# A change to a kernel

A Trainium2 kernel in Tile for eight cores. Each change is traced through the code before it is run; then its result is given, and at the end why.

## The inputs

From the reference program:

~~~python
kernel_name = 'mk_flamingo_gated_d1_seqx_r4_0bcec6'
~~~

The reference program's inputs, by name, type and shape, before any split over the cores:

~~~text
x: bfloat16 [2, 512, 1024]
ctx_4096: bfloat16 [2, 1024, 1024]
g_xattn: bfloat16 [1]
g_ffn: bfloat16 [1]
L0_xattn_x1_scale: bfloat16 [1]
L0_xattn_x1_zp: bfloat16 [1]
L0_xattn_x2_scale: bfloat16 [1]
L0_xattn_x2_zp: bfloat16 [1]
L0_ffn_W_base: bfloat16 [1024, 1024]
L0_ffn_b_base: bfloat16 [1024]
L0_ffn_W_gate: bfloat16 [8, 1024]
L0_ffn_W_thr: bfloat16 [1024]
L0_ffn_b_thr: bfloat16 [1]
L0_ffn_A_w: bfloat16 [8, 16, 1024]
L0_ffn_B_w: bfloat16 [8, 1024, 16]
~~~

## The kernel

This version passes the check below.

~~~python
import concourse.bass as bass
import concourse.tile as tile
from concourse import mybir
from concourse.masks import make_identity
from concourse.kernels.custom_comms.mesh import tile_mesh_allgather_device
F32 = mybir.dt.float32
BF = mybir.dt.bfloat16
U8 = mybir.dt.uint8
ALU = mybir.AluOpType
ACT = mybir.ActivationFunctionType
AX = mybir.AxisListType
def input_shard_spec():
    return {
        "x": ("core_a", ("core_b", "hbm"), None),
        "ctx_4096": ("core_a", None, None),
    }
def kernel(tc, ins, outs):
    nc = tc.nc
    x, ctx = ins["x"], ins["ctx_4096"]
    W, b = ins["L0_ffn_W_base"], ins["L0_ffn_b_base"]
    Wg, Wt, bt = ins["L0_ffn_W_gate"], ins["L0_ffn_W_thr"], ins["L0_ffn_b_thr"]
    A, B = ins["L0_ffn_A_w"], ins["L0_ffn_B_w"]
    out = outs[0]
    D = 1024
    with (
        tc.tile_pool(name="sb", bufs=1) as sb,
        tc.tile_pool(name="ps", bufs=2, space=bass.MemoryType.PSUM) as ps,
        tc.tile_pool(name="pa", bufs=1, space=bass.MemoryType.PSUM) as pa,
    ):
        ident = sb.tile([128, 128], BF, name="ident")
        make_identity(nc, ident[:])
        scal = sb.tile([128, 7], BF, name="scal")
        for i, n in enumerate(["g_xattn", "g_ffn", "L0_xattn_x1_scale", "L0_xattn_x1_zp", "L0_xattn_x2_scale",
                               "L0_xattn_x2_zp", "L0_ffn_b_thr"]):
            nc.gpsimd.dma_start(out=scal[:, i:i + 1], in_=ins[n][:].unsqueeze(0).to_broadcast([128, 1]))
        xt = sb.tile([128, D], BF, name="xt")
        nc.sync.dma_start(out=xt[:], in_=x[0, :, :])
        ctxt = sb.tile([128, 8, D], BF, name="ctxt")
        for k in range(8):
            nc.sync.dma_start(out=ctxt[:, k, :], in_=ctx[0, k * 128:(k + 1) * 128, :])
        Wt_ = sb.tile([128, 8, D], BF, name="Wt_")
        for k in range(8):
            nc.scalar.dma_start(out=Wt_[:, k, :], in_=W[k * 128:(k + 1) * 128, :])
        At = sb.tile([128, D], BF, name="At")
        nc.scalar.dma_start(out=At[:], in_=A[:, :, :].rearrange("e r d -> (e r) d"))
        Gt = sb.tile([9, D], BF, name="Gt")
        nc.scalar.dma_start(out=Gt[0:8, :], in_=Wg[:, :])
        nc.scalar.dma_start(out=Gt[8:9, :], in_=Wt[:].unsqueeze(0))
        Bt = sb.tile([128, 8, 128], BF, name="Bt")
        for e in range(8):
            nc.gpsimd.dma_start(out=Bt[:, :, e * 16:(e + 1) * 16], in_=B[e, :, :].rearrange("(c p) r -> p c r", p=128))
        bb = sb.tile([128, D], BF, name="bb")
        nc.gpsimd.dma_start(out=bb[:], in_=b[:].unsqueeze(0).to_broadcast([128, D]))
        sc = sb.tile([128, 16], F32, name="sc")
        nc.vector.tensor_copy(out=sc[:, 0:7], in_=scal[:])
        nc.vector.reciprocal(out=sc[:, 7:8], in_=sc[:, 2:3])
        nc.vector.reciprocal(out=sc[:, 8:9], in_=sc[:, 4:5])
        nc.scalar.activation(out=sc[:, 9:11], in_=sc[:, 0:2], func=ACT.Tanh)
        nc.vector.scalar_tensor_tensor(out=sc[:, 11:12], in0=sc[:, 2:3], scalar=sc[:, 4:5], in1=sc[:, 9:10],
                                       op0=ALU.mult, op1=ALU.mult)
        nc.vector.tensor_scalar(out=sc[:, 12:13], in0=sc[:, 6:7], scalar1=0.5, scalar2=None, op0=ALU.mult)
        half = sb.tile([128, 1], F32, name="half")
        nc.gpsimd.memset(half[:], -0.5)
        def ln_stats(src, name):
            st = sb.tile([128, 2, 6], F32, name="st" + name)
            for h in range(2):
                nc.vector.bn_stats(out=st[:, h, :], in_=src[:, h * 512:(h + 1) * 512])
            mv = sb.tile([128, 4], F32, name="mv" + name)
            nc.vector.bn_aggr(out=mv[:, 0:2], in_=st[:].rearrange("p a b -> p (a b)"))
            nc.vector.tensor_scalar_add(out=mv[:, 2:3], in0=mv[:, 1:2], scalar1=1e-5)
            nc.gpsimd.tensor_tensor(out=mv[:, 2:3], in0=mv[:, 2:3], in1=half[:], op=ALU.pow)
            return mv
        mv = ln_stats(xt, "a")
        qs = sb.tile([128, 2], F32, name="qs")
        nc.vector.tensor_tensor(out=qs[:, 0:1], in0=mv[:, 2:3], in1=sc[:, 7:8], op=ALU.mult)
        nc.vector.scalar_tensor_tensor(out=qs[:, 1:2], in0=mv[:, 0:1], scalar=qs[:, 0:1], in1=sc[:, 3:4],
                                       op0=ALU.mult, op1=ALU.subtract)
        nc.vector.tensor_scalar_mul(out=qs[:, 1:2], in0=qs[:, 1:2], scalar1=-1.0)
        u1 = sb.tile([128, D], U8, name="u1")
        nc.scalar.activation(out=u1[:], in_=xt[:], func=ACT.Identity, scale=qs[:, 0:1], bias=qs[:, 1:2])
        q1 = sb.tile([128, D], BF, name="q1")
        nc.vector.tensor_scalar(out=q1[:], in0=u1[:], scalar1=sc[:, 3:4], scalar2=None, op0=ALU.subtract)
        def transp(src, dst, name, rows=128):
            p = ps.tile([128, 8, 128], BF, name="tp")
            for j in range(8):
                nc.tensor.transpose(p[:, j, 0:rows], src[:, j * 128:(j + 1) * 128], ident[0:rows, 0:rows])
            nc.vector.tensor_copy(out=dst, in_=p[:, :, 0:rows])
        q1T = sb.tile([128, 8, 128], BF, name="q1T")
        transp(q1, q1T[:], "q1")
        u2 = sb.tile([128, 8, D], U8, name="u2")
        q2 = sb.tile([128, 8, D], BF, name="q2")
        P = pa.tile([128, D], F32, name="P")
        for k in range(8):
            nc.scalar.activation(out=u2[:, k, :], in_=ctxt[:, k, :], func=ACT.Identity, scale=sc[:, 8:9], bias=sc[:, 5:6])
            nc.vector.tensor_scalar(out=q2[:, k, :], in0=u2[:, k, :], scalar1=sc[:, 5:6], scalar2=None, op0=ALU.subtract)
            for h in range(2):
                nc.tensor.matmul(P[:, h * 512:(h + 1) * 512], q1T[:, k, :], q2[:, k, h * 512:(h + 1) * 512],
                                 start=(k == 0), stop=(k == 7))
        x1 = sb.tile([128, D], F32, name="x1")
        nc.vector.scalar_tensor_tensor(out=x1[:], in0=P[:], scalar=sc[:, 11:12], in1=xt[:], op0=ALU.mult, op1=ALU.add)
        mv2 = ln_stats(x1, "b")
        xn = sb.tile([128, D], BF, name="xn")
        nc.vector.tensor_scalar(out=xn[:], in0=x1[:], scalar1=mv2[:, 0:1], scalar2=mv2[:, 2:3],
                                op0=ALU.subtract, op1=ALU.mult)
        xnT = sb.tile([128, 8, 128], BF, name="xnT")
        transp(xn, xnT[:], "xn")
        WT = sb.tile([128, 8, D], BF, name="WT")
        for k in range(8):
            transp(Wt_[:, k, :], WT[:, :, k * 128:(k + 1) * 128], "W")
        AT = sb.tile([128, 8, 137], BF, name="AT")
        transp(At, AT[:, :, 0:128], "A")
        transp(Gt, AT[:, :, 128:137], "G", rows=9)
        BT = sb.tile([128, D], BF, name="BT")
        transp(Bt[:].rearrange("p c n -> p (c n)"), BT[:].rearrange("p (c n) -> p c n", c=8), "B")
        H = pa.tile([128, 137], F32, name="H")
        for k in range(8):
            nc.tensor.matmul(H[:], xnT[:, k, :], AT[:, k, :], start=(k == 0), stop=(k == 7))
        gt = sb.tile([128, 32], F32, name="gt")
        mx = sb.tile([128, 8], F32, name="mx")
        nc.vector.reduce_max(out=mx[:, 0:1], in_=H[:, 128:136], axis=AX.X)
        nc.vector.tensor_scalar_mul(out=mx[:, 0:1], in0=mx[:, 0:1], scalar1=-1.0)
        nc.scalar.activation(out=gt[:, 0:8], in_=H[:, 128:136], func=ACT.Exp, bias=mx[:, 0:1], accum_out=mx[:, 1:2])
        nc.scalar.activation(out=mx[:, 2:3], in_=H[:, 136:137], func=ACT.Tanh, scale=0.5, bias=sc[:, 12:13])
        nc.vector.tensor_scalar(out=mx[:, 2:3], in0=mx[:, 2:3], scalar1=0.0625, scalar2=0.0625, op0=ALU.mult, op1=ALU.add)
        nc.vector.reciprocal(out=mx[:, 4:5], in_=mx[:, 1:2])
        nc.vector.tensor_scalar(out=gt[:, 8:16], in0=gt[:, 0:8], scalar1=mx[:, 4:5], scalar2=mx[:, 2:3],
                                op0=ALU.mult, op1=ALU.subtract)
        nc.vector.tensor_scalar(out=gt[:, 8:16], in0=gt[:, 8:16], scalar1=0.0, scalar2=None, op0=ALU.max)
        nc.vector.reduce_sum(out=mx[:, 5:6], in_=gt[:, 8:16], axis=AX.X)
        nc.vector.tensor_scalar(out=mx[:, 6:7], in0=mx[:, 5:6], scalar1=0.0, scalar2=None, op0=ALU.is_equal)
        nc.vector.tensor_add(out=mx[:, 5:6], in0=mx[:, 5:6], in1=mx[:, 6:7])
        nc.vector.reciprocal(out=mx[:, 7:8], in_=mx[:, 5:6])
        nc.vector.tensor_scalar(out=gt[:, 16:24], in0=gt[:, 8:16], scalar1=mx[:, 7:8], scalar2=2.0,
                                op0=ALU.mult, op1=ALU.mult)
        hw = sb.tile([128, 8, 16], BF, name="hw")
        nc.vector.tensor_tensor(out=hw[:], in0=H[:, 0:128].rearrange("p (e r) -> p e r", e=8),
                                in1=gt[:, 16:24].unsqueeze(2).to_broadcast([128, 8, 16]), op=ALU.mult)
        hp = ps.tile([128, 8, 128], BF, name="tp")
        nc.tensor.transpose(hp[:, 0, :], hw[:].rearrange("p e r -> p (e r)"), ident[:])
        hwT = sb.tile([128, 128], BF, name="hwT")
        nc.vector.tensor_copy(out=hwT[:], in_=hp[:, 0, :])
        Y = pa.tile([128, D], F32, name="Y")
        for h in range(2):
            s = slice(h * 512, (h + 1) * 512)
            for k in range(8):
                nc.tensor.matmul(Y[:, s], xnT[:, k, :], WT[:, k, s], start=(k == 0), stop=False)
            nc.tensor.matmul(Y[:, s], hwT[:], BT[:, s], start=False, stop=True)
        x1b = sb.tile([128, D], F32, name="x1b")
        nc.vector.scalar_tensor_tensor(out=x1b[:], in0=bb[:], scalar=sc[:, 10:11], in1=x1[:], op0=ALU.mult, op1=ALU.add)
        mine = sb.tile([128, D], BF, name="mine")
        nc.vector.scalar_tensor_tensor(out=mine[:], in0=Y[:], scalar=sc[:, 10:11], in1=x1b[:], op0=ALU.mult, op1=ALU.add)
        every = sb.tile([128, 8, D], BF, name="every")
        tile_mesh_allgather_device(tc, every[:], mine[:], "R p f -> S p R f", replica_groups=[list(range(8))])
        of = out[:, :, :].rearrange("b (s p) d -> p (b s) d", p=128)
        for r in range(8):
            eng = nc.sync if r % 2 == 0 else nc.scalar
            eng.dma_start(out=of[:, r, :], in_=every[:, r, :])
~~~

## The check

Each version is built for the chip and then run in the instruction-level simulator with its race detector on. The run must end, and the outputs must be finite and agree with the reference within bounds. A version can fail by a data race, a semaphore race, a deadlock, NaN or inf, wrong values, a read of memory that it has not written, or a refusal by the build. The simulator fills memory that was never written with NaN and refuses most reads of bytes that still belong to an earlier tile. Tile gives a tile its slot at its first write; tiles of one tag take their slots in the order in which the code first writes them, while other ready work may be reordered; a deadlock over slots is found when the kernel is built. The race detector takes semaphore waits and drains, with what follows from them, as order. Queue order serves between TensorE's matmuls and transposes, except in the row-tile case below; on another engine it does not order a compute instruction's write after an earlier compute instruction's read, whatever the distance. It also counts as data races, when nothing orders them, two engines on one PSUM bank and 32-partition quadrant, reads included; two matmuls from different row tiles of one tiling mode into one bank and quadrant; and two Pool instructions in which different Q7 cores both read or both write the same 16 partitions, the cores being counted from each operand's start partition. A wait on an engine's compute instruction covers its earlier compute instructions. Most reads of SBUF or PSUM bytes last written under another tensor's name are refused, padding included.

## Change 1, to the kernel above

~~~diff
--- before.py
+++ after.py
@@ -2,23 +2,31 @@
 import concourse.tile as tile
 from concourse import mybir
 from concourse.masks import make_identity
-from concourse.kernels.custom_comms.mesh import tile_mesh_allgather_device
+from concourse.libnrt import (PhysicalAddress, logical_to_physical_core_id, get_dma_mask_from_physical)
 F32 = mybir.dt.float32
 BF = mybir.dt.bfloat16
 U8 = mybir.dt.uint8
 ALU = mybir.AluOpType
 ACT = mybir.ActivationFunctionType
 AX = mybir.AxisListType
+POOL = mybir.EngineType.Pool
 def input_shard_spec():
     return {
         "x": ("core_a", ("core_b", "hbm"), None),
-        "ctx_4096": ("core_a", None, None),
+        "ctx_4096": ("core_a", None, "hbm"),
+        "L0_ffn_W_base": ("hbm", None),
+        "L0_ffn_b_base": ("hbm",),
+        "L0_ffn_B_w": (None, "hbm", None),
     }
+def peers(arm):
+    base = arm.logical - arm.logical % 8
+    return arm.logical % 8, [PhysicalAddress.from_phys(logical_to_physical_core_id(base + r, arm.node_id_4))
+                             for r in range(8)]
 def kernel(tc, ins, outs):
     nc = tc.nc
     x, ctx = ins["x"], ins["ctx_4096"]
     W, b = ins["L0_ffn_W_base"], ins["L0_ffn_b_base"]
-    Wg, Wt, bt = ins["L0_ffn_W_gate"], ins["L0_ffn_W_thr"], ins["L0_ffn_b_thr"]
+    Wg, Wt = ins["L0_ffn_W_gate"], ins["L0_ffn_W_thr"]
     A, B = ins["L0_ffn_A_w"], ins["L0_ffn_B_w"]
     out = outs[0]
     D = 1024
@@ -27,131 +35,263 @@
         tc.tile_pool(name="ps", bufs=2, space=bass.MemoryType.PSUM) as ps,
         tc.tile_pool(name="pa", bufs=1, space=bass.MemoryType.PSUM) as pa,
     ):
+        xt = sb.tile([128, D], BF, name="xt")
+        for h in range(2):
+            nc.sync.dma_start(out=xt[:, h * 512:(h + 1) * 512], in_=x[0, :, h * 512:(h + 1) * 512])
+        scal = sb.tile([128, 7], BF, name="scal")
+        for i, n in enumerate(["L0_xattn_x2_scale", "L0_xattn_x2_zp", "L0_xattn_x1_scale", "L0_xattn_x1_zp",
+                               "g_xattn", "g_ffn", "L0_ffn_b_thr"]):
+            nc.scalar.dma_start(out=scal[:, i:i + 1], in_=ins[n][:].unsqueeze(0).to_broadcast([128, 1]))
+        ctxt = sb.tile([128, 8, 512], BF, name="ctxt")
+        for k in range(4):
+            nc.sync.dma_start(out=ctxt[:, 2 * k:2 * k + 2, :],
+                              in_=ctx[0, k * 256:(k + 1) * 256, :].rearrange("(c p) d -> p c d", p=128))
+        pid = nc.sync.partition_id()
+        offs = [(pid % 2) * 512, 512 - (pid % 2) * 512]
+        At = sb.tile([128, D], BF, name="At")
+        Gt = sb.tile([9, D], BF, name="Gt")
+        Wn = sb.tile([128, 2, 4, 512], BF, name="Wn")
+        Bt = sb.tile([128, 8, 64], BF, name="Bt")
+        row = sb.tile([2, 512], BF, name="row")
+        for h in range(2):
+            sl, src = slice(h * 512, (h + 1) * 512), bass.ds(offs[h], 512)
+            nc.sync.dma_start(out=At[:, sl], in_=A[:, :, src].rearrange("e r d -> (e r) d"))
+            nc.sync.dma_start(out=Gt[0:8, sl], in_=Wg[:, src])
+            nc.sync.dma_start(out=Gt[8:9, sl], in_=Wt[src].unsqueeze(0))
+        for h in range(2):
+            src = bass.ds(offs[h], 512)
+            nc.sync.dma_start(out=Wn[:, h, :, :], in_=W[:, src].rearrange("(c p) d -> p c d", p=128))
+        nc.sync.dma_start(out=Bt[:], in_=B[:, :, :].rearrange("e (p c) r -> p e (c r)", c=4))
+        nc.sync.dma_start(out=row[1:2, :], in_=b[:].unsqueeze(0))
+        half = sb.tile([128, 2], F32, name="half")
+        nc.gpsimd.memset(half[:], -0.5)
         ident = sb.tile([128, 128], BF, name="ident")
         make_identity(nc, ident[:])
-        scal = sb.tile([128, 7], BF, name="scal")
-        for i, n in enumerate(["g_xattn", "g_ffn", "L0_xattn_x1_scale", "L0_xattn_x1_zp", "L0_xattn_x2_scale",
-                               "L0_xattn_x2_zp", "L0_ffn_b_thr"]):
-            nc.gpsimd.dma_start(out=scal[:, i:i + 1], in_=ins[n][:].unsqueeze(0).to_broadcast([128, 1]))
-        xt = sb.tile([128, D], BF, name="xt")
-        nc.sync.dma_start(out=xt[:], in_=x[0, :, :])
-        ctxt = sb.tile([128, 8, D], BF, name="ctxt")
-        for k in range(8):
-            nc.sync.dma_start(out=ctxt[:, k, :], in_=ctx[0, k * 128:(k + 1) * 128, :])
-        Wt_ = sb.tile([128, 8, D], BF, name="Wt_")
-        for k in range(8):
-            nc.scalar.dma_start(out=Wt_[:, k, :], in_=W[k * 128:(k + 1) * 128, :])
-        At = sb.tile([128, D], BF, name="At")
-        nc.scalar.dma_start(out=At[:], in_=A[:, :, :].rearrange("e r d -> (e r) d"))
-        Gt = sb.tile([9, D], BF, name="Gt")
-        nc.scalar.dma_start(out=Gt[0:8, :], in_=Wg[:, :])
-        nc.scalar.dma_start(out=Gt[8:9, :], in_=Wt[:].unsqueeze(0))
-        Bt = sb.tile([128, 8, 128], BF, name="Bt")
-        for e in range(8):
-            nc.gpsimd.dma_start(out=Bt[:, :, e * 16:(e + 1) * 16], in_=B[e, :, :].rearrange("(c p) r -> p c r", p=128))
-        bb = sb.tile([128, D], BF, name="bb")
-        nc.gpsimd.dma_start(out=bb[:], in_=b[:].unsqueeze(0).to_broadcast([128, D]))
+        ones = sb.tile([128, 128], BF, name="ones")
+        nc.gpsimd.memset(ones[:], 1.0)
+        AT = sb.tile([128, 8, 138], BF, name="AT")
+        nc.gpsimd.memset(AT[:, :, 137:138], 1.0)
         sc = sb.tile([128, 16], F32, name="sc")
-        nc.vector.tensor_copy(out=sc[:, 0:7], in_=scal[:])
-        nc.vector.reciprocal(out=sc[:, 7:8], in_=sc[:, 2:3])
-        nc.vector.reciprocal(out=sc[:, 8:9], in_=sc[:, 4:5])
-        nc.scalar.activation(out=sc[:, 9:11], in_=sc[:, 0:2], func=ACT.Tanh)
-        nc.vector.scalar_tensor_tensor(out=sc[:, 11:12], in0=sc[:, 2:3], scalar=sc[:, 4:5], in1=sc[:, 9:10],
+        dummy = sb.tile([128, 1], F32, name="dummy")
+        nc.scalar.activation(out=dummy[:], in_=half[:, 0:1], func=ACT.Tanh)
+        nc.vector.tensor_copy(out=sc[:, 0:2], in_=scal[:, 0:2])
+        nc.vector.reciprocal(out=sc[:, 7:8], in_=sc[:, 0:1])
+        nc.vector.tensor_copy(out=sc[:, 2:4], in_=scal[:, 2:4])
+        nc.vector.reciprocal(out=sc[:, 8:9], in_=sc[:, 2:3])
+        nc.scalar.activation(out=sc[:, 9:10], in_=scal[:, 4:5], func=ACT.Tanh)
+        nc.vector.scalar_tensor_tensor(out=sc[:, 11:12], in0=sc[:, 2:3], scalar=sc[:, 0:1], in1=sc[:, 9:10],
                                        op0=ALU.mult, op1=ALU.mult)
-        nc.vector.tensor_scalar(out=sc[:, 12:13], in0=sc[:, 6:7], scalar1=0.5, scalar2=None, op0=ALU.mult)
-        half = sb.tile([128, 1], F32, name="half")
-        nc.gpsimd.memset(half[:], -0.5)
-        def ln_stats(src, name):
-            st = sb.tile([128, 2, 6], F32, name="st" + name)
+        xo = [sb.tile([128, 512], BF, name=f"xo{s}") for s in range(2)]
+        q1T = [sb.tile([128, 8, 128], BF, name=f"q1T{s}") for s in range(2)]
+        x1 = [[sb.tile([128, 4, 128], BF, name=f"x1_{s}{h}") for h in range(2)] for s in range(2)]
+        om = [sb.tile([128, 512], BF, name=f"om{s}") for s in range(2)]
+        ev = [[sb.tile([128, 512], BF, name=f"ev{s}{r}") for r in range(8)] for s in range(2)]
+        shared = [xo[0], xo[1], q1T[1], x1[0][1], x1[1][1], *ev[0][1:], *ev[1][1:]]
+        with tc.collective(replica_groups=[list(range(8))], shared_outs=[t[:] for t in shared], sems=18) as cc:
+            sx, sq, s10, s11 = cc.sems[0:4]
+            so = [[None] + list(cc.sems[4 + 7 * s:11 + 7 * s]) for s in range(2)]
+            def send(arm_pa, me, dst, out_ap, in_ap, sem):
+                cc.remote_dma(out_ap, in_ap, remote_sem=sem, pid=arm_pa[dst].pnc, routing_id=arm_pa[dst].rid,
+                              dma_engine_mask=get_dma_mask_from_physical(arm_pa[me].phys, arm_pa[dst].phys))
+            for arm in tc.SwitchCoreId([POOL], n=512):
+                me, pp = peers(arm)
+                h = me % 2
+                send(pp, me, me ^ 1, xo[1][:], xt[:, (1 - h) * 512:(2 - h) * 512], sx)
+                send(pp, me, me, xo[0][:], xt[:, h * 512:(h + 1) * 512], sx)
+            cc.wait_inc(sx, 32, acquire=[xo[0][:], xo[1][:]])
+            st = sb.tile([128, 2, 6], F32, name="st")
             for h in range(2):
-                nc.vector.bn_stats(out=st[:, h, :], in_=src[:, h * 512:(h + 1) * 512])
-            mv = sb.tile([128, 4], F32, name="mv" + name)
+                nc.vector.bn_stats(out=st[:, h, :], in_=xt[:, h * 512:(h + 1) * 512])
+            mv = sb.tile([128, 6], F32, name="mv")
             nc.vector.bn_aggr(out=mv[:, 0:2], in_=st[:].rearrange("p a b -> p (a b)"))
             nc.vector.tensor_scalar_add(out=mv[:, 2:3], in0=mv[:, 1:2], scalar1=1e-5)
-            nc.gpsimd.tensor_tensor(out=mv[:, 2:3], in0=mv[:, 2:3], in1=half[:], op=ALU.pow)
-            return mv
-        mv = ln_stats(xt, "a")
-        qs = sb.tile([128, 2], F32, name="qs")
-        nc.vector.tensor_tensor(out=qs[:, 0:1], in0=mv[:, 2:3], in1=sc[:, 7:8], op=ALU.mult)
-        nc.vector.scalar_tensor_tensor(out=qs[:, 1:2], in0=mv[:, 0:1], scalar=qs[:, 0:1], in1=sc[:, 3:4],
-                                       op0=ALU.mult, op1=ALU.subtract)
-        nc.vector.tensor_scalar_mul(out=qs[:, 1:2], in0=qs[:, 1:2], scalar1=-1.0)
-        u1 = sb.tile([128, D], U8, name="u1")
-        nc.scalar.activation(out=u1[:], in_=xt[:], func=ACT.Identity, scale=qs[:, 0:1], bias=qs[:, 1:2])
-        q1 = sb.tile([128, D], BF, name="q1")
-        nc.vector.tensor_scalar(out=q1[:], in0=u1[:], scalar1=sc[:, 3:4], scalar2=None, op0=ALU.subtract)
-        def transp(src, dst, name, rows=128):
-            p = ps.tile([128, 8, 128], BF, name="tp")
+            nc.gpsimd.tensor_tensor(out=mv[:, 3:4], in0=mv[:, 2:3], in1=half[:, 0:1], op=ALU.pow)
+            nc.vector.tensor_tensor(out=mv[:, 4:5], in0=mv[:, 3:4], in1=sc[:, 8:9], op=ALU.mult)
+            nc.vector.scalar_tensor_tensor(out=mv[:, 5:6], in0=mv[:, 0:1], scalar=mv[:, 4:5], in1=sc[:, 3:4],
+                                           op0=ALU.mult, op1=ALU.subtract)
+            u1 = sb.tile([128, D], U8, name="u1")
+            q1 = sb.tile([128, D], BF, name="q1")
+            nc.vector.tensor_scalar(out=u1[:], in0=xt[:], scalar1=mv[:, 4:5], scalar2=mv[:, 5:6],
+                                    op0=ALU.mult, op1=ALU.subtract)
+            nc.vector.tensor_scalar(out=q1[:], in0=u1[:], scalar1=sc[:, 3:4], scalar2=sc[:, 11:12],
+                                    op0=ALU.subtract, op1=ALU.mult)
+            tq = ps.tile([128, 8, 128], BF, name="tp")
             for j in range(8):
-                nc.tensor.transpose(p[:, j, 0:rows], src[:, j * 128:(j + 1) * 128], ident[0:rows, 0:rows])
-            nc.vector.tensor_copy(out=dst, in_=p[:, :, 0:rows])
-        q1T = sb.tile([128, 8, 128], BF, name="q1T")
-        transp(q1, q1T[:], "q1")
-        u2 = sb.tile([128, 8, D], U8, name="u2")
-        q2 = sb.tile([128, 8, D], BF, name="q2")
-        P = pa.tile([128, D], F32, name="P")
-        for k in range(8):
-            nc.scalar.activation(out=u2[:, k, :], in_=ctxt[:, k, :], func=ACT.Identity, scale=sc[:, 8:9], bias=sc[:, 5:6])
-            nc.vector.tensor_scalar(out=q2[:, k, :], in0=u2[:, k, :], scalar1=sc[:, 5:6], scalar2=None, op0=ALU.subtract)
-            for h in range(2):
-                nc.tensor.matmul(P[:, h * 512:(h + 1) * 512], q1T[:, k, :], q2[:, k, h * 512:(h + 1) * 512],
-                                 start=(k == 0), stop=(k == 7))
-        x1 = sb.tile([128, D], F32, name="x1")
-        nc.vector.scalar_tensor_tensor(out=x1[:], in0=P[:], scalar=sc[:, 11:12], in1=xt[:], op0=ALU.mult, op1=ALU.add)
-        mv2 = ln_stats(x1, "b")
-        xn = sb.tile([128, D], BF, name="xn")
-        nc.vector.tensor_scalar(out=xn[:], in0=x1[:], scalar1=mv2[:, 0:1], scalar2=mv2[:, 2:3],
-                                op0=ALU.subtract, op1=ALU.mult)
-        xnT = sb.tile([128, 8, 128], BF, name="xnT")
-        transp(xn, xnT[:], "xn")
-        WT = sb.tile([128, 8, D], BF, name="WT")
-        for k in range(8):
-            transp(Wt_[:, k, :], WT[:, :, k * 128:(k + 1) * 128], "W")
-        AT = sb.tile([128, 8, 137], BF, name="AT")
-        transp(At, AT[:, :, 0:128], "A")
-        transp(Gt, AT[:, :, 128:137], "G", rows=9)
-        BT = sb.tile([128, D], BF, name="BT")
-        transp(Bt[:].rearrange("p c n -> p (c n)"), BT[:].rearrange("p (c n) -> p c n", c=8), "B")
-        H = pa.tile([128, 137], F32, name="H")
-        for k in range(8):
-            nc.tensor.matmul(H[:], xnT[:, k, :], AT[:, k, :], start=(k == 0), stop=(k == 7))
-        gt = sb.tile([128, 32], F32, name="gt")
-        mx = sb.tile([128, 8], F32, name="mx")
-        nc.vector.reduce_max(out=mx[:, 0:1], in_=H[:, 128:136], axis=AX.X)
-        nc.vector.tensor_scalar_mul(out=mx[:, 0:1], in0=mx[:, 0:1], scalar1=-1.0)
-        nc.scalar.activation(out=gt[:, 0:8], in_=H[:, 128:136], func=ACT.Exp, bias=mx[:, 0:1], accum_out=mx[:, 1:2])
-        nc.scalar.activation(out=mx[:, 2:3], in_=H[:, 136:137], func=ACT.Tanh, scale=0.5, bias=sc[:, 12:13])
-        nc.vector.tensor_scalar(out=mx[:, 2:3], in0=mx[:, 2:3], scalar1=0.0625, scalar2=0.0625, op0=ALU.mult, op1=ALU.add)
-        nc.vector.reciprocal(out=mx[:, 4:5], in_=mx[:, 1:2])
-        nc.vector.tensor_scalar(out=gt[:, 8:16], in0=gt[:, 0:8], scalar1=mx[:, 4:5], scalar2=mx[:, 2:3],
-                                op0=ALU.mult, op1=ALU.subtract)
-        nc.vector.tensor_scalar(out=gt[:, 8:16], in0=gt[:, 8:16], scalar1=0.0, scalar2=None, op0=ALU.max)
-        nc.vector.reduce_sum(out=mx[:, 5:6], in_=gt[:, 8:16], axis=AX.X)
-        nc.vector.tensor_scalar(out=mx[:, 6:7], in0=mx[:, 5:6], scalar1=0.0, scalar2=None, op0=ALU.is_equal)
-        nc.vector.tensor_add(out=mx[:, 5:6], in0=mx[:, 5:6], in1=mx[:, 6:7])
-        nc.vector.reciprocal(out=mx[:, 7:8], in_=mx[:, 5:6])
-        nc.vector.tensor_scalar(out=gt[:, 16:24], in0=gt[:, 8:16], scalar1=mx[:, 7:8], scalar2=2.0,
-                                op0=ALU.mult, op1=ALU.mult)
-        hw = sb.tile([128, 8, 16], BF, name="hw")
-        nc.vector.tensor_tensor(out=hw[:], in0=H[:, 0:128].rearrange("p (e r) -> p e r", e=8),
-                                in1=gt[:, 16:24].unsqueeze(2).to_broadcast([128, 8, 16]), op=ALU.mult)
-        hp = ps.tile([128, 8, 128], BF, name="tp")
-        nc.tensor.transpose(hp[:, 0, :], hw[:].rearrange("p e r -> p (e r)"), ident[:])
-        hwT = sb.tile([128, 128], BF, name="hwT")
-        nc.vector.tensor_copy(out=hwT[:], in_=hp[:, 0, :])
-        Y = pa.tile([128, D], F32, name="Y")
-        for h in range(2):
-            s = slice(h * 512, (h + 1) * 512)
+                nc.tensor.transpose(tq[:, j, :], q1[:, j * 128:(j + 1) * 128], ident[:])
+            nc.vector.tensor_copy(out=q1T[0][:], in_=tq[:])
+            for arm in tc.SwitchCoreId([POOL], n=512):
+                me, pp = peers(arm)
+                send(pp, me, me ^ 1, q1T[1][:], q1T[0][:], sq)
+            cc.wait_inc(sq, 16, acquire=[q1T[1][:]])
+            u2 = sb.tile([128, 8, 512], U8, name="u2")
+            q2 = sb.tile([128, 8, 512], BF, name="q2")
             for k in range(8):
-                nc.tensor.matmul(Y[:, s], xnT[:, k, :], WT[:, k, s], start=(k == 0), stop=False)
-            nc.tensor.matmul(Y[:, s], hwT[:], BT[:, s], start=False, stop=True)
-        x1b = sb.tile([128, D], F32, name="x1b")
-        nc.vector.scalar_tensor_tensor(out=x1b[:], in0=bb[:], scalar=sc[:, 10:11], in1=x1[:], op0=ALU.mult, op1=ALU.add)
-        mine = sb.tile([128, D], BF, name="mine")
-        nc.vector.scalar_tensor_tensor(out=mine[:], in0=Y[:], scalar=sc[:, 10:11], in1=x1b[:], op0=ALU.mult, op1=ALU.add)
-        every = sb.tile([128, 8, D], BF, name="every")
-        tile_mesh_allgather_device(tc, every[:], mine[:], "R p f -> S p R f", replica_groups=[list(range(8))])
+                if k in (1, 4, 7):
+                    nc.gpsimd.tensor_scalar(out=u2[:, k, :], in0=ctxt[:, k, :], scalar1=sc[:, 7:8], scalar2=sc[:, 1:2],
+                                            op0=ALU.mult, op1=ALU.add)
+                else:
+                    nc.scalar.activation(out=u2[:, k, :], in_=ctxt[:, k, :], func=ACT.Identity,
+                                         scale=sc[:, 7:8], bias=sc[:, 1:2])
+                nc.vector.tensor_scalar(out=q2[:, k, :], in0=u2[:, k, :], scalar1=sc[:, 1:2], scalar2=None,
+                                        op0=ALU.subtract)
+            P = [pa.tile([128, 4, 128], F32, name=f"P{s}") for s in range(2)]
+            def mm1(s):
+                n = 0
+                for k in range(8):
+                    for m in range(4):
+                        nc.tensor.matmul(P[s][:, m, :], q2[:, k, m * 128:(m + 1) * 128], q1T[s][:, k, :],
+                                         start=(n == 0), stop=False, skip_group_check=True)
+                        n += 1
+                for m in range(4):
+                    nc.tensor.matmul(P[s][:, m, :], xo[s][:, m * 128:(m + 1) * 128], ident[:],
+                                     start=False, stop=True, skip_group_check=True)
+            def a_weights():
+                t = ps.tile([128, 8, 128], BF, name="tp")
+                for j in range(8):
+                    nc.tensor.transpose(t[:, j, :], At[:, j * 128:(j + 1) * 128], ident[:])
+                nc.vector.tensor_copy(out=AT[:, :, 0:128], in_=t[:])
+                t = ps.tile([128, 8, 128], BF, name="tp")
+                for j in range(8):
+                    nc.tensor.transpose(t[:, j, 0:9], Gt[:, j * 128:(j + 1) * 128], ident[0:9, 0:9])
+                nc.vector.tensor_copy(out=AT[:, :, 128:136], in_=t[:, :, 0:8])
+                nc.vector.tensor_scalar(out=AT[:, :, 136:137], in0=t[:, :, 8:9], scalar1=0.5, scalar2=None, op0=ALU.mult)
+            WT = sb.tile([128, 8, 512], BF, name="WT")
+            def w_weights(i):
+                t = ps.tile([128, 2, 4, 128], BF, name="tp")
+                for kk in range(2):
+                    k = 2 * i + kk
+                    for c in range(4):
+                        nc.tensor.transpose(t[:, kk, c, :], Wn[:, k // 4, c, (k % 4) * 128:(k % 4 + 1) * 128], ident[:])
+                dst = WT[:, 2 * i:2 * i + 2, :].rearrange("p a b -> p (a b)")
+                if i % 2:
+                    nc.scalar.activation(out=dst, in_=t[:].rearrange("p a b c -> p (a b c)"), func=ACT.Copy)
+                else:
+                    nc.vector.tensor_copy(out=dst, in_=t[:].rearrange("p a b c -> p (a b c)"))
+            BT = sb.tile([128, 128, 4], BF, name="BT")
+            def b_weights():
+                t = ps.tile([128, 4, 128], BF, name="tp")
+                for c in range(4):
+                    nc.tensor.transpose(t[:, c, :], Bt[:].rearrange("p e (c r) -> p c e r", c=4)[:, c, :, :], ident[:])
+                nc.vector.tensor_scalar(out=BT[:].rearrange("p o c -> p c o"), in0=t[:], scalar1=2.0, scalar2=None,
+                                        op0=ALU.mult)
+            mm1(0)
+            nc.vector.tensor_copy(out=x1[0][0][:], in_=P[0][:])
+            for arm in tc.SwitchCoreId([POOL], n=512):
+                me, pp = peers(arm)
+                send(pp, me, me ^ 1, x1[1][1][:], x1[0][0][:], s11)
+            cc.wait_inc(s11, 16, acquire=[x1[1][1][:]])
+            a_weights()
+            mm1(1)
+            nc.vector.tensor_copy(out=x1[1][0][:], in_=P[1][:])
+            for arm in tc.SwitchCoreId([POOL], n=512):
+                me, pp = peers(arm)
+                send(pp, me, me ^ 1, x1[0][1][:], x1[1][0][:], s10)
+            cc.wait_inc(s10, 16, acquire=[x1[0][1][:]])
+            sa_ps = ps.tile([128, 138], F32, name="tp")
+            for k in range(8):
+                nc.tensor.matmul(sa_ps[:], ones[:], AT[:, k, :], start=(k == 0), stop=(k == 7))
+            sA = sb.tile([128, 138], F32, name="sA")
+            nc.vector.tensor_copy(out=sA[:], in_=sa_ps[:])
+            nc.scalar.activation(out=sc[:, 10:11], in_=scal[:, 5:6], func=ACT.Tanh)
+            nc.vector.tensor_scalar(out=sc[:, 12:13], in0=scal[:, 6:7], scalar1=0.5, scalar2=None, op0=ALU.mult)
+            HG = [pa.tile([128, 266], F32, name=f"HG{s}") for s in range(2)]
+            def hg(s):
+                for k in range(8):
+                    l = x1[s][k // 4][:, k % 4, :]
+                    nc.tensor.matmul(HG[s][:, 0:138], l, AT[:, k, :], start=(k == 0), stop=(k == 7), skip_group_check=True)
+                    nc.tensor.matmul(HG[s][:, 138:266], l, l, start=False, stop=(k == 7), skip_group_check=True)
+            Y = [pa.tile([128, 512], F32, name=f"Y{s}") for s in range(2)]
+            def yw(s):
+                for k in range(8):
+                    nc.tensor.matmul(Y[s][:], x1[s][k // 4][:, k % 4, :], WT[:, k, :], start=(k == 0), stop=False)
+            R = [sb.tile([128, 512], BF, name=f"R{s}") for s in range(2)]
+            def resid(s):
+                t = ps.tile([128, 4, 128], BF, name="tp")
+                for m in range(4):
+                    nc.tensor.transpose(t[:, m, :], x1[s][0][:, m, :], ident[:])
+                nc.scalar.activation(out=R[s][:], in_=t[:].rearrange("p m d -> p (m d)"), func=ACT.Copy)
+            gv = [sb.tile([128, 16], F32, name=f"gv{s}") for s in range(2)]
+            vv = [sb.tile([128, 16], F32, name=f"vv{s}") for s in range(2)]
+            hc = [sb.tile([128, 138], F32, name=f"hc{s}") for s in range(2)]
+            hw = [sb.tile([128, 128], BF, name=f"hw{s}") for s in range(2)]
+            hwT = [sb.tile([128, 128], BF, name=f"hwT{s}") for s in range(2)]
+            ms = [sb.tile([128, 2], BF, name=f"ms{s}") for s in range(2)]
+            msT = [sb.tile([2, 128], BF, name=f"msT{s}") for s in range(2)]
+            junk = sb.tile([128, 128], F32, name="junk")
+            def gate(s):
+                g, v, H = gv[s], vv[s], HG[s]
+                nc.vector.tensor_scalar(out=g[:, 0:1], in0=H[:, 137:138], scalar1=-1.0 / D, scalar2=None, op0=ALU.mult)
+                nc.vector.scalar_tensor_tensor(out=junk[:], in0=H[:, 138:266], scalar=1.0 / D, in1=ident[:],
+                                               op0=ALU.mult, op1=ALU.mult, accum_out=g[:, 1:2])
+                nc.vector.tensor_tensor(out=g[:, 11:12], in0=g[:, 0:1], in1=g[:, 0:1], op=ALU.mult)
+                nc.vector.tensor_scalar(out=g[:, 2:3], in0=g[:, 1:2], scalar1=g[:, 11:12], scalar2=0.0,
+                                        op0=ALU.subtract, op1=ALU.max)
+                nc.vector.tensor_scalar_add(out=g[:, 2:3], in0=g[:, 2:3], scalar1=1e-5)
+                nc.gpsimd.tensor_tensor(out=g[:, 3:4], in0=g[:, 2:3], in1=half[:, 0:1], op=ALU.pow)
+                nc.vector.scalar_tensor_tensor(out=hc[s][:], in0=sA[:], scalar=g[:, 0:1], in1=H[:, 0:138],
+                                               op0=ALU.mult, op1=ALU.add)
+                nc.vector.reduce_max(out=g[:, 4:5], in_=hc[s][:, 128:136], axis=AX.X)
+                nc.vector.scalar_tensor_tensor(out=g[:, 5:6], in0=g[:, 4:5], scalar=-1.0, in1=g[:, 3:4],
+                                               op0=ALU.mult, op1=ALU.mult)
+                nc.scalar.activation(out=v[:, 0:8], in_=hc[s][:, 128:136], func=ACT.Exp, scale=g[:, 3:4],
+                                     bias=g[:, 5:6], accum_out=g[:, 6:7])
+                nc.scalar.activation(out=g[:, 7:8], in_=hc[s][:, 136:137], func=ACT.Tanh, scale=g[:, 3:4],
+                                     bias=sc[:, 12:13])
+                nc.vector.tensor_scalar(out=g[:, 7:8], in0=g[:, 7:8], scalar1=0.0625, scalar2=0.0625,
+                                        op0=ALU.mult, op1=ALU.add)
+                nc.vector.tensor_tensor(out=g[:, 7:8], in0=g[:, 7:8], in1=g[:, 6:7], op=ALU.mult)
+                nc.vector.tensor_scalar(out=v[:, 8:16], in0=v[:, 0:8], scalar1=g[:, 7:8], scalar2=0.0,
+                                        op0=ALU.subtract, op1=ALU.max)
+                nc.vector.reduce_sum(out=g[:, 8:9], in_=v[:, 8:16], axis=AX.X)
+                nc.vector.scalar_tensor_tensor(out=g[:, 9:10], in0=g[:, 8:9], scalar=0.0, in1=g[:, 8:9],
+                                               op0=ALU.is_equal, op1=ALU.add)
+                nc.vector.reciprocal(out=g[:, 10:11], in_=g[:, 9:10])
+                nc.vector.tensor_scalar(out=v[:, 8:16], in0=v[:, 8:16], scalar1=g[:, 10:11], scalar2=None, op0=ALU.mult)
+                nc.vector.tensor_tensor(out=hw[s][:].rearrange("p (e r) -> p e r", e=8),
+                                        in0=hc[s][:, 0:128].rearrange("p (e r) -> p e r", e=8),
+                                        in1=v[:, 8:16].unsqueeze(2).to_broadcast([128, 8, 16]), op=ALU.mult)
+                nc.vector.tensor_copy(out=ms[s][:, 0:1], in_=g[:, 0:1])
+                nc.vector.tensor_tensor(out=ms[s][:, 1:2], in0=g[:, 2:3], in1=g[:, 3:4], op=ALU.mult)
+                nc.vector.tensor_tensor(out=g[:, 12:13], in0=sc[:, 10:11], in1=g[:, 3:4], op=ALU.mult)
+            def finish(s):
+                t = ps.tile([128, 128], BF, name="tp")
+                nc.tensor.transpose(t[0:2, :], ms[s][:], ident[:])
+                nc.vector.tensor_copy(out=msT[s][:], in_=t[0:2, :])
+                t = ps.tile([128, 128], BF, name="tp")
+                nc.tensor.transpose(t[:], hw[s][:], ident[:])
+                nc.vector.tensor_copy(out=hwT[s][:], in_=t[:])
+                nc.tensor.matmul(Y[s][:], msT[s][:], row[:], start=False, stop=False)
+                nc.tensor.matmul(Y[s][:], hwT[s][:], BT[:].rearrange("p o c -> p (o c)"), start=False, stop=True)
+                nc.vector.scalar_tensor_tensor(out=om[s][:], in0=Y[s][:], scalar=gv[s][:, 12:13], in1=R[s][:],
+                                               op0=ALU.mult, op1=ALU.add)
+                for arm in tc.SwitchCoreId([POOL], n=512):
+                    me, pp = peers(arm)
+                    if me == 0:
+                        for r in range(1, 8):
+                            cc.wait_inc(so[s][r], 16 if r < 4 else 8, acquire=[ev[s][r][:]])
+                    else:
+                        send(pp, me, 0, ev[s][me][:], om[s][:], so[s][me])
+            hg(1)
+            gate(1)
+            for i in range(4):
+                w_weights(i)
+            ws_ps = ps.tile([128, 512], F32, name="tp")
+            for k in range(8):
+                nc.tensor.matmul(ws_ps[0:1, :], ones[:, 0:1], WT[:, k, :], start=(k == 0), stop=(k == 7))
+            nc.scalar.activation(out=row[0:1, :], in_=ws_ps[0:1, :], func=ACT.Copy)
+            b_weights()
+            hg(0)
+            resid(1)
+            yw(1)
+            finish(1)
+            gate(0)
+            resid(0)
+            yw(0)
+            finish(0)
         of = out[:, :, :].rearrange("b (s p) d -> p (b s) d", p=128)
-        for r in range(8):
-            eng = nc.sync if r % 2 == 0 else nc.scalar
-            eng.dma_start(out=of[:, r, :], in_=every[:, r, :])
+        i = 0
+        with tc.If(pid == 0):
+            for s in (1, 0):
+                for r in range(8):
+                    src = om[s] if r == 0 else ev[s][r]
+                    nc.sync.dma_start(out=of[:, r ^ s, (r % 2) * 512:(r % 2 + 1) * 512], in_=src[:])
~~~

### Trace

**Step 1. Hunks in order.**
- Imports and spec: the mesh all-gather goes; `libnrt` helpers and `peers` come in. `ctx` columns, `W` rows, `b` and `B` rows are now split over "hbm".
- Loads: `ctxt` [128,8,512], `Wn`, `At`, `Gt`, `Bt`, `row`, with the register offsets `offs`.
- Constants: `scal` and `sc` reordered; `ones`; column 137 of `AT`.
- Collective: 18 semaphores (`sx`, `sq`, `s10`, `s11`, `so`), shared tiles `xo`, `q1T[1]`, `x1[*][1]`, `ev`.
- Attention: feature-major `P[0..1]`, one bank each, pair exchanges.
- - FFN: `HG[0..1]`, `Y[0..1]`, folded layer norm, seven-way send to core 0.
- Output: sixteen DMAs under `tc.If(pid == 0)`.

**Step 2. Do the PSUM tags fit?** Tag "tp" has two slots. Its largest members are [128,8,128] BF, 2048 bytes, and [128,512] F32, 2048 bytes, so it takes two banks. `pa` holds P0, P1 (2048 bytes each), HG0, HG1 (266*4 = 1064, padded to a bank) and Y0, Y1. That gives 2+6 = 8 banks, exactly all of them. Matmul outputs each stay inside one bank.

**Step 3. Can "tp" slots deadlock?** First writes run: `tq`, two in `a_weights`, `sa_ps`, four `w_weights`, `ws_ps`, `b_weights`, then `resid(1)`, two in `finish(1)`, and the same for 0. Each tile is filled and then evacuated by Vector or ScalarE into SBUF; no evacuation needs a later "tp" tile. In `finish`, the first `t` is read by the copy to `msT` before the third one is needed. No cycle.

**Step 4. Does `mm1` accumulate correctly in one bank?** `start=(n == 0)` with `n += 1` inside the `m` loop: only k=0, m=0 starts. By the Trainium skill's PSUM page, that clears the whole bank's bits over the written quadrants. k=0, m=1..3 then hit clear bits and overwrite disjoint columns 128..511; k=1 onwards adds; the last four matmuls add `xo[s]` transposed through `ident`. M is 128, so all four quadrants are covered. `hg` follows the same idiom: at k=0 the first matmul clears the bank and writes 0:138, and the Gram matmul with `start=False` overwrites 138:266. k=7 adds both. Sound.

**Step 5. Quantisation indices.** `scal` is now x2_scale, x2_zp, x1_scale, x1_zp, g_xattn, g_ffn, b_thr. `sc[:,7]` = 1/x2_scale, `sc[:,8]` = 1/x1_scale, `sc[:,11]` = x1_scale * x2_scale * tanh(g_xattn). `mv[:,5]` = mean*a - zp, and `u1` = x*a - `mv[:,5]` = (x-mean)*a + zp, equal to the former formula without its negation. `u2` = ctx/x2_scale + x2_zp. The output scale moves into `q1`, costing one bf16 rounding.

**Step 6. Which half is whose?** Take core 2 (h=0) and core 3 (h=1). Core 3 sends `xt[:, 0:512]` to core 2's `xo[1]`: core 3's tokens, core 2's columns. `q1T[0]` goes to the peer's `q1T[1]`. P[0] is own tokens and P[1] the peer's tokens, both in the own half. Core 2 sends `x1[0][0]` into core 3's `x1[1][1]` (peer tokens, other half), and `x1[1][0]` into core 3's `x1[0][1]` (core 3's own tokens, other half). So chunks 0..3 are the own half and 4..7 the other. `offs` is [0,512] on even and [512,0] on odd cores, and `At`, `Gt`, `Wn` load in that order. Consistent.

**Step 7. Weight layouts.** `Wn` row c*128+p gives `WT[:, k, c*128+p]`. `Bt` row is p*4+c; `BT[:, o, c]` flattens to o*4+c, the same row. Operand `Bt[...][:, c, :, :]` is [128,8,16], partition in dim 0 and 128 later elements. A three-dimensional stationary pattern is not ruled out in the SBUF page; whether the builder asserts a two-dimensional shape is not shown.

**Step 8. Layer norm algebra.** AT column 137 of ones gives sum(x1); the diagonal of the Gram block gives sum(x1²)/D through `accum_out=g[:, 1:2]`, if that accumulator sums, which the printed lines do not show. `hc` = H - mean*sA. Y adds `msT`·`row` = -mean*colsum(WT) + std*b, and the final scale tanh(g_ffn)*rstd turns std*b into b. `hw` lacks rstd and gets it there. `BT` holds the factor 2. The gate compares exp against 0.0625*(1+tanh)*sum, equivalent after normalisation. The zero-sum case becomes 0+1. Finite throughout.

**Step 9. Unwritten bytes?** `row[1]` comes from DMA, `row[0]` from ScalarE before `finish(1)`. AT columns 0:128, 128:136, 136 and 137 are all written before `sa_ps`. The nine-column transposes write 2-byte pairs, so an odd count zeroes one slot after; only columns 0..8 are read. `ms` has both columns. `t[0:2]` alone is read. Nothing missing.

**Step 10. Operand rules.** GpSimd computes on `half`, `ident`, `ones`, AT, `ctxt`, `sc`, u2, `mv`, `g`: all SBUF. Vector instructions on HG or Y have one PSUM tensor each (`sA`, `ident` and `R` are SBUF). All Pool operands start at partition 0, so Q7 cores keep their own 16 partitions. The K=2 matmul `msT`×`row` enters Y's bank next to K=128 ones, but these differ in tiling mode rather than being two row tiles of one mode.

**Step 11. Semaphore counts.** `cc.sems[0:4]`, then 4..10 and 11..17, these one per sender and pass: 18 in all. `sx` meets two sends, 32 = 16+16, and only the full sum passes. `sq`, `s11` and `s10` take 16 each. `so` waits 16 for r<4 and 8 for r≥4. Can 8 be met early? That depends on how many engines `get_dma_mask_from_physical` selects from the upper four cores towards core 0; the helper's body is left out. A selection of eight engines would make 8 the full count.

**Step 12. Cross-core waiting.** Each exchange sends before it waits in code. On core 0, `finish(1)` blocks Pool on seven senders; they need only exchanges core 0 has already sent. `gate(0)`'s `pow` on core 0 comes afterwards and no peer needs it. `om`, `ev` and the sent halves are each written once, so no buffer is reused under a transfer. How the builder orders `wait_inc` against a pending send is not printed.

**Step 13. Output.** Core r's `om[0]` is block r, `om[1]` is block r^1, column half r%2; `of[:, r ^ s, ...]` matches for r=0 (blocks 0, 1), r=3 (3, 2) and r=7 (7, 6). All sixteen regions are distinct and cover 8×1024. Core 0's waits sit in the Pool arm with `acquire=[ev...]`, which gives the final DMAs their dependency. Only core 0 writes `out`; whether other cores' copies are compared is not shown.

**Step 14. Weighing.** No printed line yields a fault. Open points are the 8-count, the core-0-only output and the accumulator's operation. The riskiest new access is the final DMA reading `ev[s][r]`, closed by `cc.wait_inc(so[s][r], 16 if r < 4 else 8, acquire=[ev[s][r][:]])`. The forecast is a pass.

Verdict before the run: it passes the check (chance of passing: 74 in 100).

### Result

The version was refused by the build.

~~~text
AssertionError: matmul: the stationary operand (lhsT) lowers to [[512, 128], [64, 8], [1, 16]], which must be a [K, M] pattern with exactly one free dimension (got 3 dims including the partition dim); slice or rearrange lhsT so its free dims merge (the compiler back end: "RHS AP can only have one free dimension")
~~~

## Trying a fix

The message refuses a stationary operand with three dimensions. It is the input of the transpose in `b_weights`. `Bt` is [128, 8, 64], so a partition row has 512 elements, giving [512, 128]. Slicing out one `c` leaves eight `e` blocks 64 apart, [64, 8], each with 16 contiguous `r`, [1, 16]. The blocks cannot merge because 64 is not 16. Change 1 set this off with the layout `p e (c r)`, whose access step 7 left open. A repair can put all 128 `(e, r)` elements of one `c` side by side. Storing `Bt` as [128, 4, 128] at the load does that without another on-chip copy. One DMA per `e` keeps the row order p*4+c. The other printed stationary operands each have one free dimension.

~~~diff
--- before.py
+++ after.py
@@ -52,5 +52,5 @@
         Gt = sb.tile([9, D], BF, name="Gt")
         Wn = sb.tile([128, 2, 4, 512], BF, name="Wn")
-        Bt = sb.tile([128, 8, 64], BF, name="Bt")
+        Bt = sb.tile([128, 4, 128], BF, name="Bt")
         row = sb.tile([2, 512], BF, name="row")
         for h in range(2):
@@ -62,5 +62,6 @@
             src = bass.ds(offs[h], 512)
             nc.sync.dma_start(out=Wn[:, h, :, :], in_=W[:, src].rearrange("(c p) d -> p c d", p=128))
-        nc.sync.dma_start(out=Bt[:], in_=B[:, :, :].rearrange("e (p c) r -> p e (c r)", c=4))
+        for e in range(8):
+            nc.sync.dma_start(out=Bt[:, :, e * 16:(e + 1) * 16], in_=B[e, :, :].rearrange("(p c) r -> p c r", c=4))
         nc.sync.dma_start(out=row[1:2, :], in_=b[:].unsqueeze(0))
         half = sb.tile([128, 2], F32, name="half")
@@ -172,5 +173,5 @@
                 t = ps.tile([128, 4, 128], BF, name="tp")
                 for c in range(4):
-                    nc.tensor.transpose(t[:, c, :], Bt[:].rearrange("p e (c r) -> p c e r", c=4)[:, c, :, :], ident[:])
+                    nc.tensor.transpose(t[:, c, :], Bt[:, c, :], ident[:])
                 nc.vector.tensor_scalar(out=BT[:].rearrange("p o c -> p c o"), in0=t[:], scalar1=2.0, scalar2=None,
                                         op0=ALU.mult)
~~~

`Bt[:, c, :]` lowers to 128 partitions and one run of 128 elements, and its transpose has rows e*16+r, as `hwT` has. The tile still takes 1024 bytes per partition. Eight DMAs fill disjoint columns, in the form that the passing kernel used. The build stopped before `finish`, the send to core 0 and the conditional output, so a second fault may be hidden there, with the count of 8 the main doubt. A pass is somewhat more likely than not. Chance of passing: 64 in 100.

The patched version passed the check.

The run confirms the cure: every transpose operand in `b_weights` is now one run of 128 elements, and the values agree with the reference. The patched version was not run on a chip. The patch gives up the single DMA for `Bt`, which becomes eight, and keeps the rest of the change. The forecast's main doubt, the wait for 8 on senders 4 to 7, met no objection. No other place needed mending for the check to pass.

## Why change 1 failed

The rule comes from the build's own message: a stationary operand must be a [K, M] pattern whose free dimensions merge into exactly one. A transpose is built as a matmul with the data as `lhsT`, so its source falls under this rule.

In the earlier kernel each expert's block was loaded at `e * 16:(e + 1) * 16`, and `transp` took contiguous 128-column slices of the flattened tile, which protected these lines.

On a chip. The build refuses this version, so no program exists and nothing reaches a chip.

The trace in hindsight. Step 7 reached the deciding operand, `[:, c, :, :]`, and wrote its shape as [128,8,16]. It then let the matter go because a builder assertion "is not shown", and step 14 dropped it from the open points. The trace never computed the steps. Step 14's "No printed line yields a fault" is false, since the build refuses the transpose line in `b_weights`. The other transpose sources in the change merge to one free run, `hw[s][:]` and the `Wn` slices among them.

One clause of step 12 is also false: "`finish(1)` blocks Pool on seven senders". By default `cc.wait_inc` executes nothing and holds no engine. Core 0's later accesses to the `acquire=` buffers wait, here the final output DMAs that read `ev`. Step 13's dependency rests on that same declaration and stands. The trace named no second fault, and the patched version passed without one showing.

To carry over. When a change alters the layout or slicing of a matmul's stationary operand, or of the data operand of `nc.tensor.transpose`, which becomes one, compute its steps and check that its free dimensions merge into one.
